# A change to a kernel

A Trainium2 kernel in Tile for eight cores. Each change is traced through the code before it is run; then its result is given, and at the end why.

## The inputs

From the reference program:

~~~python
kernel_name = 'mk_adj_resnorm_d4_adj_r2_ce3f48'
~~~

The reference program's inputs, by name, type and shape, before any split over the cores:

~~~text
x: bfloat16 [5120, 64]
adj: bfloat16 [5120, 5120]
L0_gnn_W_u: bfloat16 [64, 64]
L0_gnn_diag_u: bfloat16 [2048]
L0_gnn_par_u: bfloat16 [2]
L0_gnn_W_i: bfloat16 [64, 64]
L0_gnn_diag_i: bfloat16 [3072]
L0_gnn_par_i: bfloat16 [2]
L0_gnn_ln_gamma: bfloat16 [64]
L0_gnn_ln_beta: bfloat16 [64]
L2_gnn_W: bfloat16 [128, 64]
L2_gnn_b: bfloat16 [64]
L3_gnn_weight: bfloat16 [4, 64, 64]
L3_gnn_bias: bfloat16 [64]
~~~

## The kernel

This version passes the check below.

~~~python
from contextlib import ExitStack
import numpy as np
import ml_dtypes
import concourse.bass as bass
import concourse.tile as tile
from concourse import mybir
from concourse.masks import make_identity
BF = mybir.dt.bfloat16
F32 = mybir.dt.float32
ALU = mybir.AluOpType
ACTF = mybir.ActivationFunctionType
AX = mybir.AxisListType
ENG = mybir.EngineType
P = 128
NR = 8
MC = 5
F = 64
NPAN = 5
GROUPS = [list(range(8))]
LN_EPS = 1e-5
def input_shard_spec():
    c8 = ("core_a", "core_b", "hbm")
    return {"x": (c8, None), "adj": (c8, None)}
def _select_table():
    t = np.zeros((8, 40, 10), np.float32)
    for c in range(8):
        for m in range(5):
            q = c * 5 + m
            t[c, q, m if q < 16 else 5 + m] = 1.0
    return t.astype(ml_dtypes.bfloat16)
HOP = 0.13
PEHOP = 0.2
GATE = (15, 19)
LOADED = 23.06
HB = {0: (0, 0), 1: (1, 0), 2: (1, 1), 3: (2, 0), 4: (3, 0)}
HN = {0: 1, 1: 2, 2: 1, 3: 1}
class Order:
    def __init__(self, rings):
        self.free = {"pe": 0.0, "dve": 0.0, "act": 0.0, "pool": 0.0}
        self.done = {}
        self.waiting = {}
        self.ready = []
        self.count = 0
        self.rings = {tag: (n, []) for tag, n in rings.items()}
        self.wire = 0.0
        self.kind = None
    def add(self, key, eng, fn, deps=(), prio=0.0, at=0.0, slot=None, rel=None):
        deps = [d if isinstance(d, tuple) and len(d) == 2 and isinstance(d[1], float) else (d, None) for d in deps]
        t = dict(key=key, eng=eng, fn=fn, prio=(prio, self.count), at=at, slot=slot, rel=rel, left=0)
        self.count += 1
        for d, lat in deps:
            if d in self.done:
                self._arrive(t, d, lat)
            else:
                t["left"] += 1
                self.waiting.setdefault(d, []).append((t, lat))
        if not t["left"]:
            self.ready.append(t)
    def _arrive(self, t, d, lat):
        when, src = self.done[d]
        if lat is None:
            lat = 0.0 if src == "net" else PEHOP if "pe" in (src, t["eng"][0][0]) and not src == t["eng"][0][0] else HOP
            if src == "pe" and t["eng"][0][0] == "pe":
                lat = 0.0
        t["at"] = max(t["at"], when + lat)
    def _finish(self, key, when, src):
        self.done[key] = (when, src)
        for t, lat in self.waiting.pop(key, ()):
            self._arrive(t, key, lat)
            t["left"] -= 1
            if not t["left"]:
                self.ready.append(t)
    def run(self):
        while self.ready:
            cands = {}
            for t in self.ready:
                at = t["at"]
                if t["slot"]:
                    n, ring = self.rings[t["slot"]]
                    if len(ring) >= n:
                        if ring[-n] not in self.done:
                            continue
                        at = max(at, self.done[ring[-n]][0] + PEHOP)
                for e, dur in t["eng"]:
                    cands.setdefault(e, []).append((max(at, self.free[e]), t["prio"], dur, e, t))
            best = None
            for e, cs in cands.items():
                c = min(cs, key=lambda c: c[:2])
                if e == "pool":
                    c = min((d for d in cs if d[0] <= c[0] + 0.2), key=lambda c: (c[1], c[0]))
                if e in ("dve", "act"):
                    c = min((d for d in cs if d[0] <= c[0] + 0.3 * c[2]), key=lambda c: (c[1], c[0]))
                if best is None or c[:3] < best[:3]:
                    best = c
            start, _, dur, e, t = best
            if e == "pe":
                kind = t["slot"] == "q"
                dur += 0.11 * (kind != self.kind)
                self.kind = kind
                if start - self.free["pe"] > 0.3:
                    self.idle(int((16 if start < 9 else 15) * (start - self.free["pe"])))
            self.ready.remove(t)
            if t["slot"]:
                self.rings[t["slot"]][1].append(t["rel"])
            if len(t["eng"]) > 1:
                t["fn"](e)
            else:
                t["fn"]()
            self.free[e] = start + dur
            if e == "pool":
                go = max(start + 0.38, self.wire, min(LOADED, start + 4.2))
                self.wire = go + 0.364
                self._finish(t["key"], self.wire + 0.32, "net")
            else:
                self._finish(t["key"], start + dur, e)
        assert not self.waiting, list(self.waiting)[:5]
def kernel(tc, ins, outs):
    nc = tc.nc
    x, adj, out = ins["x"], ins["adj"], outs[0]
    table = nc.inline_tensor(_select_table(), name="chunk_select")
    with (
        tc.sbuf_pool(name="big", bufs=1) as big,
        tc.sbuf_pool(name="const", bufs=1) as cst,
        ExitStack() as late_pools,
        tc.manual_schedule(engines={ENG.PE, ENG.DVE, ENG.Activation, ENG.Pool, ENG.SP}),
    ):
        V, S, T = nc.vector, nc.scalar, nc.tensor
        early_pools = ExitStack()
        pacc = early_pools.enter_context(tc.psum_pool(name="pacc", bufs=1))
        ptr = early_pools.enter_context(tc.psum_pool(name="ptr", bufs=1))
        pz = early_pools.enter_context(tc.psum_pool(name="pz", bufs=1))
        pools = {}
        rings = {"tr": 3, "z": 1, "q": 3}
        turns = dict.fromkeys(rings, 0)
        def turn(tag, shape, dt, name):
            turns[tag] += 1
            pool = ptr if tag == "tr" else pz if tag == "z" else late("q")
            return pool.tile(shape, dt, name=name, tag=f"{tag}{turns[tag] % rings[tag]}")
        def late(which):
            if not pools:
                early_pools.close()
                pools["q"] = late_pools.enter_context(tc.psum_pool(name="psmall", bufs=1, reuse_waits="tile"))
                pools["acc"] = late_pools.enter_context(tc.psum_pool(name="pstage", bufs=1, reuse_waits="tile"))
            return pools[which]
        def sb(name, shape, dt=F32):
            return cst.tile(shape, dt, name=name)
        ident = sb("ident", [P, P], BF)
        make_identity(nc, ident[:])
        warm = sb("warm", [P, F], BF)
        V.memset(warm[:], 0.0)
        xb = sb("xb", [P, MC, F], BF)
        nc.sync.dma_start(out=xb[:], in_=x[:, :].rearrange("(m p) f -> p m f", p=P))
        wui = sb("wui", [F, 2, F], BF)
        d40 = sb("d40", [40, P], BF)
        par = sb("par", [P, 4], BF)
        nc.sync.dma_start(out=wui[:, 0, :], in_=ins["L0_gnn_W_u"][:, :])
        nc.gpsimd.dma_start(out=wui[:, 1, :], in_=ins["L0_gnn_W_i"][:, :])
        nc.gpsimd.dma_start(out=d40[0:16, :], in_=ins["L0_gnn_diag_u"][:].rearrange("(q p) -> q p", p=P))
        nc.gpsimd.dma_start(out=d40[16:40, :], in_=ins["L0_gnn_diag_i"][:].rearrange("(q p) -> q p", p=P))
        nc.sync.dma_start(out=par[:, 0:2], in_=ins["L0_gnn_par_u"][:].partition_broadcast(P))
        pid = S.partition_id()
        sel = sb("sel", [40, 10], BF)
        S.dma_start(out=sel[:], in_=table[bass.ds(pid, 1), :, :].rearrange("a q m -> (a q) m"))
        S.dma_start(out=par[:, 2:4], in_=ins["L0_gnn_par_i"][:].partition_broadcast(P))
        S.preload_act_table(ACTF.Sqrt)
        anat = {}
        gam = sb("gam", [P, F + 1], BF)
        vecs = sb("vecs", [P, 3, F], BF)
        for p in range(NPAN):
            for m in range(MC):
                t = big.tile([P, 1024], BF, name=f"an{p}_{m}")
                nc.sync.dma_start(out=t[:], in_=adj[m * P:(m + 1) * P, p * 1024:(p + 1) * 1024])
                anat[p, m] = t
            if p == 1:
                nc.sync.dma_start(out=gam[:, 0:F], in_=ins["L0_gnn_ln_gamma"][:].partition_broadcast(P))
                nc.sync.dma_start(out=vecs[:, 0, :], in_=ins["L0_gnn_ln_beta"][:].partition_broadcast(P))
        V.memset(gam[:, F:F + 1], 1.0)
        bet, b2v, b3v = (vecs[:, i, :] for i in range(3))
        w2 = sb("w2", [F, 2, F], BF)
        w3r = sb("w3r", [F, 4, F], BF)
        def late_loads(after):
            for dst, src in (
                (b2v, ins["L2_gnn_b"][:].partition_broadcast(P)),
                (b3v, ins["L3_gnn_bias"][:].partition_broadcast(P)),
                (w2[:, 0, :], ins["L2_gnn_W"][64:128, :]),
                (w2[:, 1, :], ins["L2_gnn_W"][0:64, :]),
                (w3r[:], ins["L3_gnn_weight"][:, :, :].rearrange("k i o -> i k o")),
            ):
                load = nc.sync.dma_start(out=dst, in_=src)
                tc.add_manual_dep(load.ins, after.ins.name, mybir.DependencyInfo(mybir.DependencyClass.Sync, mybir.DependencyReason.DATA), reason="late load")
        epsc, onec = sb("epsc", [P, 1]), sb("onec", [P, 1])
        V.memset(epsc[:], LN_EPS)
        V.memset(onec[:], 1.0)
        zg = [sb(f"zg{p}", [P, NR, 80], BF) for p in range(NPAN)]
        for t in zg:
            V.memset(t[:, :, 64:65], 1.0)
        zr = [sb(f"zr{p}", [P, NR, F], BF) for p in range(NPAN)]
        rw = sb("rw", [F, 3, F], BF)
        V.tensor_scalar(rw[:, 0, :], ident[0:64, 0:64], -1.0 / 64, None, ALU.add)
        cen = rw[:, 0, :]
        STAGES = ("x1", "y", "b3", "b2", "b1")
        ev = {(s, m): sb(f"ev_{s}{m}", [P, NR, F], BF) for s in STAGES for m in range(MC)}
        ev.update({("o", m): sb(f"ev_o{m}", [P, NR * F], BF) for m in range(MC)})
        shared = [t[:] for t in zg] + [t[:] for t in zr] + [t[:] for t in ev.values()]
        with tc.collective(replica_groups=GROUPS, shared_outs=shared, sems=2 * NPAN + 6 * MC) as cc:
            sems = list(cc.sems)
            od = Order(rings)
            def broadcast(dst, src, **pattern):
                s = sems.pop(0)
                inc = cc.remote_dma_broadcast_einops(dst, src, remote_sem=s, **pattern)
                cc.wait_inc(s, inc, acquire=[dst])
            def gather(key, dst, src, dep, prio):
                od.add(key, [("pool", 0.06)], lambda: broadcast(dst, src, repeat="R p f -> S p R f"), [dep], prio)
            def vec(key, dur, fn, deps, prio, at=0.0):
                od.add(key, [("dve", dur)], fn, deps, prio, at)
            def act(key, dur, fn, deps, prio, at=0.0):
                od.add(key, [("act", dur)], fn, deps, prio, at)
            wps = turn("tr", [F, F], F32, "wps")
            for _ in range(40):
                T.matmul(wps[:], lhsT=warm[:], rhs=warm[:], start=True, stop=True)
            od.free["pe"] = 2.5
            od.free["act"] = 3.5
            wm, pp, dsc = sb("wm", [F, 2]), sb("pp", [P, 2]), sb("dsc", [P, 2, MC])
            xt, e, et = sb("xt", [F, MC, P], BF), sb("e", [P, MC, F], BF), sb("et", [P, MC, F])
            ps = {}
            def emit_xt():
                ps["xt"] = turn("z", [F, MC, P], BF, "xtp")
                for m in range(MC):
                    T.transpose(ps["xt"][:, m, :], xb[:, m, :], ident[:])
            def emit_d():
                ps["d"] = turn("tr", [P, 10], F32, "dps")
                T.matmul(ps["d"][:], lhsT=d40[:], rhs=sel[:], start=True, stop=True)
            def emit_ep(i):
                ms = range(2 * i, min(2 * i + 2, MC))
                def f():
                    if i:
                        t = h_bank(1 + i)[:, 0:len(ms) * 3 * F].rearrange("p (m k f) -> p m k f", m=len(ms), k=3)
                    else:
                        t = turn("z", [P, 2, 3, F], F32, "ep0")
                    for j, m in enumerate(ms):
                        ps["e", m] = t[:, j, :, :]
                        T.matmul(t[:, j, :, :], lhsT=xt[:, m, :], rhs=rw[:], start=(j == 0), stop=(j == len(ms) - 1), skip_group_check=True)
                return f
            od.add("xtT", [("pe", 0.4)], emit_xt, prio=-5, at=2.5, slot="z", rel="xt")
            vec("xt", 0.4, lambda: V.tensor_copy(out=xt[:], in_=ps["xt"][:]), ["xtT"], -6)
            vec("wm", 0.14, lambda: V.tensor_reduce(wm[:], wui[:], AX.X, ALU.add), [], -5, at=3.0)
            vec("wc", 0.2, lambda: V.scalar_tensor_tensor(rw[:, 1:3, :], wm[:].unsqueeze(2).broadcast_to((F, 2, F)), -1.0 / 64, wui[:], ALU.mult, ALU.add), ["wm"], -5)
            vec("pp", 0.07, lambda: V.tensor_tensor(pp[:], par[:, 0:4:2], par[:, 1:4:2], ALU.mult), [], -5, at=4.1)
            for i in range(3):
                last = ("e", min(2 * i + 1, MC - 1))
                od.add(("ep", i), [("pe", 0.2)], emit_ep(i), ["xt", "wc"] + ["d"] * (i > 0), -5, slot=None if i else "z", rel=last)
            ex = sb("ex", [P, MC, F])
            for m in range(MC):
                act(("ex", m), 0.2, lambda m=m: S.copy(out=ex[:, m, :], in_=ps["e", m][:, 0, :]), [("ep", m // 2)], -5)
            od.add("d", [("pe", 0.06)], emit_d, [("ep", 0)], -4.5, at=4.4, slot="tr", rel="dsc1")
            for k in range(2):
                vec(f"dsc{k}", 0.13, lambda k=k: V.tensor_scalar(dsc[:, k, :], ps["d"][:, 5 * k:5 * k + 5], pp[:, k:k + 1], None, ALU.mult), ["d", "pp"], -5)
            for m in range(MC):
                vec(("et", m), 0.2, lambda m=m: V.scalar_tensor_tensor(et[:, m, :], ps["e", m][:, 1, :], dsc[:, 0, m:m + 1], ex[:, m, :], ALU.mult, ALU.add), ["dsc1", ("ex", m)], -4)
                vec(("e", m), 0.2, lambda m=m: V.scalar_tensor_tensor(e[:, m, :], ps["e", m][:, 2, :], dsc[:, 1, m:m + 1], et[:, m, :], ALU.mult, ALU.add), [("et", m)], -4)
            at, acc, seen = {}, {}, {}
            def flags(key, n):
                seen[key] = seen.get(key, 0) + 1
                return dict(start=seen[key] == 1, stop=seen[key] == n, skip_group_check=True)
            def h_bank(b):
                if b not in acc:
                    acc[b] = pacc.tile([P, 512], F32, name=f"acc_h{b}")
                return acc[b]
            def h_acc(o):
                b, j = HB[o]
                return b, h_bank(b)[:, j * 65:j * 65 + 65]
            def accumulator(s, o):
                if (s, o) not in acc:
                    acc[s, o] = late("acc").tile([P, F], F32, name=f"acc_{s}{o}", tag=f"acc{o}")
                return acc[s, o]
            def emit_t(p, m):
                def f():
                    tp = ps["T", p, m] = turn("tr", [P, 8, P], BF, f"tp{p}_{m}")
                    for b in range(8):
                        T.transpose(tp[:, b, :], anat[p, m][:, b * P:(b + 1) * P], ident[:])
                return f
            def emit_at(p, m):
                def f(eng):
                    t = at[p, m] = big.tile([P, 8, P], BF, name=f"at{p}_{m}")
                    if eng == "dve":
                        V.tensor_copy(out=t[:], in_=ps["T", p, m][:])
                    else:
                        S.copy(out=t[:], in_=ps["T", p, m][:])
                return f
            def emit_z(p, m):
                def f():
                    if ("z", p) not in ps:
                        ps["z", p] = turn("z", [P, NR, F], F32, f"zt{p}")
                    for b in range(8):
                        T.matmul(ps["z", p][:, b, :], lhsT=anat[p, m][:, b * P:(b + 1) * P], rhs=e[:, m, :], **flags(("z", p), 40))
                return f
            def emit_h(p, o):
                def f():
                    bank, a = h_acc(o)
                    for b in range(8):
                        T.matmul(a, lhsT=at[p, o][:, b, :], rhs=zg[p][:, b, 0:65], **flags(("h", bank), 40 * HN[bank]))
                return f
            zp, zm, gate = {}, {}, sb("gate", [1, 1], BF)
            for p in range(NPAN):
                for m in range(MC):
                    i = p * MC + m
                    arr = 4.5 + 0.795 * i + 0.2 * (i > 9)
                    od.add(("T", p, m), [("pe", 0.53)], emit_t(p, m), [("ep", 2)], prio=i + 0.5, at=arr, slot="tr", rel=("at", p, m))
                    od.add(("at", p, m), [("dve", 0.6), ("act", 0.9)], emit_at(p, m), [("T", p, m)], prio=i)
                    od.add(("z", p, m), [("pe", 0.265)], emit_z(p, m), [("e", m)], prio=i - 20, at=arr,
                           slot="z" if m == 0 else None, rel=("zp", p))
                    od.add(("h", p, m), [("pe", 0.265)], emit_h(p, m), [("at", p, m), ("zg", p)], prio=100 + m * NPAN + p)
                zp[p], zm[p] = sb(f"zp{p}", [P, NR, F], BF), sb(f"zm{p}", [P, F], BF)
                zdone = [("z", p, m) for m in range(MC)]
                def emit_zp(eng, p=p):
                    (V.tensor_copy if eng == "dve" else S.copy)(out=zp[p][:], in_=ps["z", p][:])
                def emit_zr(p=p):
                    if p < 2:
                        nc.gpsimd.tensor_copy(out=gate[:], in_=anat[GATE[p] // MC, GATE[p] % MC][0:1, 0:1])
                    broadcast(zr[p][:], zp[p][:], rearrange="R p S f -> S p R f")
                od.add(("zp", p), [("act", 0.5), ("dve", 0.6)], emit_zp, zdone, -3)
                od.add(("zr", p), [("pool", 0.06)], emit_zr, [("zp", p)], prio=-50, at=4.5 + 0.795 * (22 if p == 3 else GATE[min(p, 1)]))
                def reduce(p=p):
                    with nc.allow_low_precision("bf16 exchange operand"):
                        r = V.tensor_reduce(zm[p][:], zr[p][:].rearrange("p r f -> p f r"), AX.X, ALU.add)
                    if p == NPAN - 1:
                        late_loads(r)
                vec(("zm", p), 0.62, reduce, [("zr", p)], -3)
                gather(("zg", p), zg[p][:, :, 0:64], zm[p][:], ("zm", p), 0)
            xb2 = sb("xb2", [P, MC, F])
            bm, betc, b3c = sb("bm", [P, 2]), sb("betc", [P, F]), sb("b3c", [P, F])
            w3 = sb("w3", [F, 4, F], BF)
            cw3 = sb("cw3", [F, 4, F], BF)
            def emit_cp():
                ps["cp"] = turn("q", [F, 4, F], F32, "cp")
                T.matmul(ps["cp"][:], lhsT=cen, rhs=w3[:], start=True, stop=True)
            for i, (n, src, dst, at0, dep) in enumerate((("bet", bet, betc, 14.5, []), ("b3", b3v, b3c, 0.0, [(("zm", NPAN - 1), 4.0)]))):
                vec(n + "m", 0.14, lambda i=i, src=src: V.tensor_reduce(bm[:, i:i + 1], src, AX.X, ALU.add), dep, 90 + 200 * i, at=at0)
                vec(n + "c", 0.14, lambda i=i, src=src, dst=dst: V.scalar_tensor_tensor(dst[:], bm[:, i:i + 1].broadcast_to((P, F)), -1.0 / 64, src, ALU.mult, ALU.add), [n + "m"], 90 + 200 * i)
            vec("xb2", 0.4, lambda: V.scalar_tensor_tensor(xb2[:], ex[:], 2.0, betc[:].unsqueeze(1).broadcast_to((P, MC, F)), ALU.mult, ALU.add), ["betc"], 90)
            act("w3a", 0.2, lambda: S.copy(out=w3[:, 0, :], in_=w3r[:, 3, :]), [(("zm", NPAN - 1), 4.0)], 290)
            act("w3b", 0.2, lambda: S.copy(out=w3[:, 1, :], in_=w3r[:, 2, :]), [(("zm", NPAN - 1), 4.0)], 290)
            act("w3c", 0.2, lambda: S.copy(out=w3[:, 3, :], in_=w3r[:, 0, :]), [(("zm", NPAN - 1), 4.0)], 290)
            vec("w3d", 0.14, lambda: V.tensor_tensor(w3[:, 2, :], w3r[:, 1, :], w3r[:, 3, :], ALU.subtract), [(("zm", NPAN - 1), 4.0)], 290)
            wm3 = sb("wm3", [F, 4])
            od.add("cp", [("pe", 0.14)], emit_cp, ["w3a", "w3b", "w3c", "w3d", ("g", "x1", 3)], 200, slot="q", rel="cw3")
            vec("cwm", 0.33, lambda: V.tensor_reduce(wm3[:], ps["cp"][:], AX.X, ALU.add), ["cp"], 300)
            vec("cw3", 0.33, lambda: V.scalar_tensor_tensor(cw3[:], wm3[:].unsqueeze(2).broadcast_to((F, 4, F)), -1.0 / 64, ps["cp"][:], ALU.mult, ALU.add), ["cwm"], 300)
            rdeg = sb("rdeg", [P, MC])
            tdeg = sb("tdeg", [P, MC, F + 1])
            x1, x1p, x2, xa = sb("x1", [P, MC, F], BF), sb("x1p", [P, MC, F]), sb("x2", [P, MC, F]), sb("xa", [P, MC, F])
            u3, xw, fin = sb("u3", [P, MC, F], BF), sb("xw", [P, MC, 3, F]), sb("fin", [P, MC, F])
            finb = sb("finb", [P, MC, F], BF)
            def stats(key, o, u, dep, pr, eps=epsc[:], deps=[]):
                st, mv, sd = sb(f"{key}st{o}", [P, 6]), sb(f"{key}mv{o}", [P, 2]), sb(f"{key}sd{o}", [P, 1])
                vec((key + "st", o), 0.135, lambda: V.bn_stats(st[:], u), [dep], pr)
                vec((key + "mv", o), 0.075, lambda: V.bn_aggr(mv[:], st[:]), [(key + "st", o)], pr)
                act((key + "sd", o), 0.19, lambda: S.activation(sd[:], mv[:, 1:2], ACTF.Sqrt, bias=eps), [(key + "mv", o)] + deps, pr)
                vec((key + "rs", o), 0.075, lambda: V.reciprocal(sd[:], sd[:]), [(key + "sd", o)], pr)
                return mv[:, 0:1], sd[:]
            def through(key, o, srct, dep, rhs, width, pr, deps=[]):
                t = sb(f"{key}t{o}", [F, P], BF)
                def tr():
                    ps[key, "T", o] = turn("q", [F, P], BF, f"{key}tp{o}")
                    T.transpose(ps[key, "T", o][:], srct, ident[:])
                def cpy(eng):
                    (V.tensor_copy if eng == "dve" else S.copy)(out=t[:], in_=ps[key, "T", o][:])
                def mm():
                    ps[key, o] = turn("q", [P, width // F, F], F32, f"{key}p{o}")
                    T.matmul(ps[key, o][:], lhsT=t[:], rhs=rhs[:], start=True, stop=True)
                od.add((key + "T", o), [("pe", 0.07)], tr, [dep], pr, slot="q", rel=(key + "c", o))
                od.add((key + "c", o), [("act", 0.18), ("dve", 0.14)], cpy, [(key + "T", o)], pr)
                od.add((key + "mm", o), [("pe", width / 1950)], mm, [(key + "c", o)] + deps, pr, slot="q", rel=(key + "rel", o))
            def units_done(s, o):
                return [("h", p, m) for p in range(NPAN) for m in range(MC) if HB[m][0] == HB[o][0]] if s == "h" else [(s, o, k) for k in range(MC)]
            def epi0(o, pr):
                a = lambda: h_acc(o)[1]
                sq, var, sd, t, u = sb(f"sq{o}", [P, F]), sb(f"var{o}", [P, 1]), sb(f"sd0{o}", [P, 1]), tdeg[:, o, :], sb(f"u{o}", [P, F])
                act(("sq", o), 0.2, lambda: S.activation(sq[:], a()[:, 0:64], ACTF.Square, scale=0.125, accum_out=var[:]), units_done("h", o), pr)
                vec(("t", o), 0.135, lambda: V.tensor_tensor(t, a(), gam[:], ALU.mult), [("sq", m) for m in range(MC) if HB[m][0] == HB[o][0]], pr)
                act(("sd0", o), 0.19, lambda: S.activation(sd[:], var[:], ACTF.Sqrt, bias=epsc[:]), [("sq", o)], pr)
                en = sb(f"en0{o}", [P, 1])
                vec(("u0", o), 0.196, lambda: V.scalar_tensor_tensor(u[:], xb2[:, o, :], sd[:], t[:, 0:F], ALU.mult, ALU.add), [("sd0", o), ("t", o), "xb2"], pr)
                vec(("en0", o), 0.13, lambda: V.tensor_scalar(en[:], sd[:], sd[:], LN_EPS, ALU.mult, ALU.mult), [("sd0", o)], pr + 1)
                mean, rs = stats("l0", o, u[:], ("u0", o), pr, en[:], [("en0", o)])
                vec(("x1", o), 0.223, lambda: V.tensor_scalar(x1[:, o, :], u[:], mean, rs, ALU.subtract, ALU.mult), [("l0rs", o)], pr)
                gather(("g", "x1", o), ev["x1", o][:], x1[:, o, :], ("x1", o), pr)
                act(("x1p", o), 0.25, lambda: S.activation(x1p[:, o, :], x1[:, o, :], ACTF.Identity, scale=0.9, bias=onec[:]), [("x1", o)], pr + 60)
            yos = [sb(f"yo{o}", [P, F], BF) for o in range(MC)]
            def epi1(o, pr):
                a = lambda: acc["x1", o]
                j, os, u, us, c = sb(f"j1{o}", [P, F]), sb(f"os{o}", [P, 1]), sb(f"u1{o}", [P, F]), sb(f"us{o}", [P, 1]), sb(f"c{o}", [P, F], BF)
                vec(("os", o), 0.135, lambda: V.scalar_tensor_tensor(j[:], a()[:], -0.01, x1[:, o, :], ALU.mult, ALU.mult, accum_out=os[:]), units_done("x1", o), pr)
                act(("u1", o), 0.33, lambda: S.activation(u[:], x1p[:, o, :], ACTF.Identity, bias=os[:], accum_out=us[:]), [("os", o), ("x1p", o)], pr)
                vec(("c", o), 0.135, lambda: V.scalar_tensor_tensor(c[:], us[:].broadcast_to((P, F)), -1.0 / 64, u[:], ALU.mult, ALU.add), [("u1", o)], pr)
                j2, ssq, rs = sb(f"j1s{o}", [P, F]), sb(f"ssq{o}", [P, 1]), sb(f"l1rs{o}", [P, 1])
                through("y", o, c[:], ("c", o), w2, 128, pr)
                act(("l1sq", o), 0.24, lambda: S.activation(j2[:], c[:], ACTF.Square, scale=0.125, accum_out=ssq[:]), [("c", o)], pr + 1)
                act(("l1sd", o), 0.19, lambda: S.activation(rs[:], ssq[:], ACTF.Sqrt, bias=epsc[:]), [("l1sq", o)], pr + 1)
                vec(("l1rs", o), 0.075, lambda: V.reciprocal(rs[:], rs[:]), [("l1sd", o)], pr)
                yp = lambda k: ps["y", o][:, k, :]
                yo = yos[o]
                vec(("yo", o), 0.192, lambda: V.tensor_scalar(yo[:], yp(0), rs[:], None, ALU.mult), [("ymm", o), ("l1rs", o)], pr)
                gather(("g", "y", o), ev["y", o][:], yo[:], ("yo", o), pr)
                vec(("yrel", o), 0.196, lambda: V.scalar_tensor_tensor(xa[:, o, :], yp(1), rs[:], b2v, ALU.mult, ALU.add), [("yo", o)], pr + 5)
                act(("x2", o), 0.2, lambda: S.activation(x2[:, o, :], c[:], ACTF.Copy, scale=rs[:]), [("l1rs", o), ("c", o)], pr + 60)
            def epi2(o, pr):
                a = lambda: acc["y", o]
                zz, r, j, ss, bo = sb(f"zz{o}", [P, F]), sb(f"r{o}", [P, F]), sb(f"j2{o}", [P, F]), sb(f"ss{o}", [P, 1]), sb(f"bo3{o}", [P, F], BF)
                vec(("zz", o), 0.196, lambda: V.scalar_tensor_tensor(zz[:], a()[:], rdeg[:, o:o + 1], xa[:, o, :], ALU.mult, ALU.add), units_done("y", o) + [("yrel", o), "rdeg"], pr)
                vec(("ss", o), 0.135, lambda: V.scalar_tensor_tensor(j[:], zz[:], 0.0, zz[:], ALU.max, ALU.mult, accum_out=ss[:]), [("zz", o)], pr)
                act(("r", o), 0.147, lambda: S.activation(r[:], zz[:], ACTF.Relu), [("zz", o)], pr)
                act(("nr", o), 0.094, lambda: S.activation(ss[:], ss[:], ACTF.Sqrt), [("ss", o)], pr)
                vec(("nm", o), 0.07, lambda: V.tensor_scalar(ss[:], ss[:], 1e-12, None, ALU.max), [("nr", o)], pr)
                en = sb(f"en{o}", [P, 1])
                vec(("u3", o), 0.196, lambda: V.scalar_tensor_tensor(u3[:, o, :], x2[:, o, :], ss[:], r[:], ALU.mult, ALU.add), [("nm", o), ("r", o), ("x2", o)], pr)
                act(("en", o), 0.1, lambda: S.activation(en[:], ss[:], ACTF.Square, scale=LN_EPS ** 0.5), [("nm", o)], pr + 1)
                mean, rs = stats("l2", o, u3[:, o, :], ("u3", o), pr + 1, en[:], [("en", o)])
                through("b", o, u3[:, o, :], ("u3", o), cw3, 256, pr, ["cw3"])
                vec(("bo3", o), 0.192, lambda: V.tensor_scalar(bo[:], ps["b", o][:, 0, :], rs, None, ALU.mult), [("bmm", o), ("l2rs", o)], pr)
                gather(("g", "b3", o), ev["b3", o][:], bo[:], ("bo3", o), pr)
                act(("brel", o), 0.304, lambda: S.activation(xw[:, o, :, :], ps["b", o][:, 1:4, :], ACTF.Copy, scale=rs), [("bo3", o)], pr + 5)
                vec(("f0", o), 0.223, lambda: V.tensor_scalar(fin[:, o, :], u3[:, o, :], mean, rs, ALU.subtract, ALU.mult), [("l2rs", o), ("bo3", MC - 1)], pr + 150)
                vec(("f1", o), 0.135, lambda: V.tensor_tensor(fin[:, o, :], fin[:, o, :], xw[:, o, 2, :], ALU.add), [("f0", o), ("brel", o)], pr + 150)
                vec(("f2", o), 0.135, lambda: V.tensor_tensor(fin[:, o, :], fin[:, o, :], b3c[:], ALU.add), [("f1", o)], pr + 150)
            def epi34(s, nxt, o, pr):
                bo = sb(f"bo_{s}{o}", [P, F], BF)
                k = 0 if s == "b3" else 1
                vec((s, "bo", o), 0.196, lambda: V.scalar_tensor_tensor(bo[:], acc[s, o][:], 2.0, xw[:, o, k, :], ALU.mult, ALU.add), units_done(s, o) + [("brel", o)], pr)
                gather(("g", nxt, o), ev[nxt, o][:], bo[:], (s, "bo", o), pr)
                if s == "b3":
                    vec(("fin", o), 0.135, lambda: V.tensor_tensor(finb[:, o, :], fin[:, o, :], bo[:], ALU.subtract), [("f2", o), (s, "bo", o)], pr + 150)
            def epi5(o, pr):
                a, ob, sq, rs = lambda: acc["b1", o][:], sb(f"ob{o}", [P, F], BF), sb(f"sq5{o}", [P, F]), sb(f"rs5{o}", [P, 1])
                act(("sq5", o), 0.24, lambda: S.activation(sq[:], a(), ACTF.Square, scale=0.125, accum_out=rs[:]), units_done("b1", o), pr)
                act(("sd5", o), 0.19, lambda: S.activation(rs[:], rs[:], ACTF.Sqrt, bias=epsc[:]), [("sq5", o)], pr)
                vec(("rs5", o), 0.075, lambda: V.reciprocal(rs[:], rs[:]), [("sd5", o)], pr)
                vec(("ob", o), 0.192, lambda: V.tensor_scalar(ob[:], a(), rs[:], None, ALU.mult), [("rs5", o)], pr)
                def fin_out():
                    g = ev["o", o]
                    broadcast(g[:], ob[:], repeat="R (a b) f -> S (R a) (b f)", sizes=dict(b=8))
                    for m, eng in {2: (), 3: (), 4: ((3, S), (2, S), (4, nc.sync))}.get(o, ((o, nc.sync),)):
                        eng.dma_start(out=out[:, :].rearrange("(r m a b) f -> m r a (b f)", m=MC, a=16, b=8)[m], in_=ev["o", m][:])
                od.add(("g", "o", o), [("pool", 0.06)], fin_out, [("ob", o)], pr)
            def unit(s, o, k):
                def f():
                    a = accumulator(s, o)
                    if s == "b1" and k == MC - 1:
                        T.matmul(a[:], lhsT=ident[:], rhs=finb[:, o, :], **flags((s, o), 41))
                    for r in range(NR):
                        kc = r * MC + k
                        T.matmul(a[:], lhsT=at[kc // 8, o][:, kc % 8, :], rhs=ev[s, k][:, r, :], **flags((s, o), 41 if s in ("y", "b1") else 40))
                    if s == "y" and k == o:
                        T.matmul(a[:], lhsT=ident[:], rhs=yos[o][:], **flags((s, o), 41))
                return f
            for o in range(MC):
                epi0(o, 100 + o)
            vec("rd0", 0.07, lambda: V.tensor_scalar(rdeg[:], tdeg[:, :, F], 1.0, 1.0, ALU.add, ALU.max), [("x1", m) for m in range(MC)], 160)
            vec("rdeg", 0.08, lambda: V.reciprocal(rdeg[:], rdeg[:]), ["rd0"], 160)
            reads = {"x1": lambda o: [((n, m), -10.0) for n in ("t", "sq") for m in range(MC)], "y": lambda o: [("os", o)], "b3": lambda o: [("zz", o)],
                     "b2": lambda o: [("b3", "bo", o)], "b1": lambda o: [("b2", "bo", o)]}
            for i, s in enumerate(STAGES):
                base = 200 * (i + 1)
                for o in range(MC):
                    for k in range(MC):
                        prio = base + (20 + 5 * o + k if o > 2 else 9 + 2 * o + k if s == "x1" and k > 2 else k * 3 + o)
                        od.add((s, o, k), [("pe", 0.265)], unit(s, o, k), [("g", s, k)] + [("at", p, o) for p in range(NPAN)] + reads[s](o) + [("fin", o)] * (s == "b1" and k == MC - 1), prio)
                    pr = base - 50 + o
                    if s == "x1":
                        epi1(o, pr)
                    elif s == "y":
                        epi2(o, pr)
                    elif s == "b1":
                        epi5(o, pr)
                    else:
                        epi34(s, STAGES[i + 1], o, pr)
            def idle(n):
                if pools:
                    s = max((i for i, s in enumerate(STAGES) if ("g", s, 0) in od.done or (STAGES[max(i - 1, 0)], 0, MC - 1) in od.done), default=0)
                    s = STAGES[s]
                    if (s, 0) in seen or s == "x1" or not all(d in od.done for d in reads[s](0)):
                        return
                    t = accumulator(s, 0)
                elif ("h", 0) in seen:
                    return
                else:
                    t = h_acc(0)[1]
                for _ in range(n):
                    T.matmul(t[0:F, 0:F], lhsT=warm[:], rhs=warm[:], start=True, stop=True)
            od.idle = idle
            od.run()
~~~

## The check

Each version is built for the chip and then run in the instruction-level simulator with its race detector on. The run must end, and the outputs must be finite and agree with the reference within bounds. A version can fail by a data race, a semaphore race, a deadlock, NaN or inf, wrong values, a read of memory that it has not written, or a refusal by the build. The simulator fills memory that was never written with NaN and refuses most reads of bytes that still belong to an earlier tile. Tile gives a tile its slot at its first write; tiles of one tag take their slots in the order in which the code first writes them, while other ready work may be reordered; a deadlock over slots is found when the kernel is built.

## Change 1, to the kernel above

~~~diff
--- before.py
+++ after.py
@@ -43,7 +43,6 @@
         self.count = 0
         self.rings = {tag: (n, []) for tag, n in rings.items()}
         self.wire = 0.0
-        self.kind = None
     def add(self, key, eng, fn, deps=(), prio=0.0, at=0.0, slot=None, rel=None):
         deps = [d if isinstance(d, tuple) and len(d) == 2 and isinstance(d[1], float) else (d, None) for d in deps]
         t = dict(key=key, eng=eng, fn=fn, prio=(prio, self.count), at=at, slot=slot, rel=rel, left=0)
@@ -94,9 +93,6 @@
                     best = c
             start, _, dur, e, t = best
             if e == "pe":
-                kind = t["slot"] == "q"
-                dur += 0.11 * (kind != self.kind)
-                self.kind = kind
                 if start - self.free["pe"] > 0.3:
                     self.idle(int((16 if start < 9 else 15) * (start - self.free["pe"])))
             self.ready.remove(t)
@@ -176,14 +172,14 @@
                 nc.sync.dma_start(out=vecs[:, 0, :], in_=ins["L0_gnn_ln_beta"][:].partition_broadcast(P))
         V.memset(gam[:, F:F + 1], 1.0)
         bet, b2v, b3v = (vecs[:, i, :] for i in range(3))
-        w2 = sb("w2", [F, 2, F], BF)
+        w2 = sb("w2", [P, 2, F], BF)
         w3r = sb("w3r", [F, 4, F], BF)
         def late_loads(after):
             for dst, src in (
                 (b2v, ins["L2_gnn_b"][:].partition_broadcast(P)),
                 (b3v, ins["L3_gnn_bias"][:].partition_broadcast(P)),
-                (w2[:, 0, :], ins["L2_gnn_W"][64:128, :]),
-                (w2[:, 1, :], ins["L2_gnn_W"][0:64, :]),
+                (w2[0:F, 0, :], ins["L2_gnn_W"][64:128, :]),
+                (w2[0:F, 1, :], ins["L2_gnn_W"][0:64, :]),
                 (w3r[:], ins["L3_gnn_weight"][:, :, :].rearrange("k i o -> i k o")),
             ):
                 load = nc.sync.dma_start(out=dst, in_=src)
@@ -191,6 +187,11 @@
         epsc, onec = sb("epsc", [P, 1]), sb("onec", [P, 1])
         V.memset(epsc[:], LN_EPS)
         V.memset(onec[:], 1.0)
+        cpad, u3, cw3 = sb("cpad", [P, MC, P], BF), sb("upad", [P, MC, P], BF), sb("cw3", [P, 4, F], BF)
+        V.memset(cpad[:, :, F:P], 0.0)
+        V.memset(u3[:, :, F:P], 0.0)
+        V.memset(w2[F:P, :, :], 0.0)
+        V.memset(cw3[F:P, :, :], 0.0)
         zg = [sb(f"zg{p}", [P, NR, 80], BF) for p in range(NPAN)]
         for t in zg:
             V.memset(t[:, :, 64:65], 1.0)
@@ -330,7 +331,6 @@
             xb2 = sb("xb2", [P, MC, F])
             bm, betc, b3c = sb("bm", [P, 2]), sb("betc", [P, F]), sb("b3c", [P, F])
             w3 = sb("w3", [F, 4, F], BF)
-            cw3 = sb("cw3", [F, 4, F], BF)
             def emit_cp():
                 ps["cp"] = turn("q", [F, 4, F], F32, "cp")
                 T.matmul(ps["cp"][:], lhsT=cen, rhs=w3[:], start=True, stop=True)
@@ -345,11 +345,11 @@
             wm3 = sb("wm3", [F, 4])
             od.add("cp", [("pe", 0.14)], emit_cp, ["w3a", "w3b", "w3c", "w3d", ("g", "x1", 3)], 200, slot="q", rel="cw3")
             vec("cwm", 0.33, lambda: V.tensor_reduce(wm3[:], ps["cp"][:], AX.X, ALU.add), ["cp"], 300)
-            vec("cw3", 0.33, lambda: V.scalar_tensor_tensor(cw3[:], wm3[:].unsqueeze(2).broadcast_to((F, 4, F)), -1.0 / 64, ps["cp"][:], ALU.mult, ALU.add), ["cwm"], 300)
+            vec("cw3", 0.33, lambda: V.scalar_tensor_tensor(cw3[0:F, :, :], wm3[:].unsqueeze(2).broadcast_to((F, 4, F)), -1.0 / 64, ps["cp"][:], ALU.mult, ALU.add), ["cwm"], 300)
             rdeg = sb("rdeg", [P, MC])
             tdeg = sb("tdeg", [P, MC, F + 1])
             x1, x1p, x2, xa = sb("x1", [P, MC, F], BF), sb("x1p", [P, MC, F]), sb("x2", [P, MC, F]), sb("xa", [P, MC, F])
-            u3, xw, fin = sb("u3", [P, MC, F], BF), sb("xw", [P, MC, 3, F]), sb("fin", [P, MC, F])
+            xw, fin = sb("xw", [P, MC, 3, F]), sb("fin", [P, MC, F])
             finb = sb("finb", [P, MC, F], BF)
             def stats(key, o, u, dep, pr, eps=epsc[:], deps=[]):
                 st, mv, sd = sb(f"{key}st{o}", [P, 6]), sb(f"{key}mv{o}", [P, 2]), sb(f"{key}sd{o}", [P, 1])
@@ -359,9 +359,9 @@
                 vec((key + "rs", o), 0.075, lambda: V.reciprocal(sd[:], sd[:]), [(key + "sd", o)], pr)
                 return mv[:, 0:1], sd[:]
             def through(key, o, srct, dep, rhs, width, pr, deps=[]):
-                t = sb(f"{key}t{o}", [F, P], BF)
+                t = sb(f"{key}t{o}", [P, P], BF)
                 def tr():
-                    ps[key, "T", o] = turn("q", [F, P], BF, f"{key}tp{o}")
+                    ps[key, "T", o] = turn("q", [P, P], BF, f"{key}tp{o}")
                     T.transpose(ps[key, "T", o][:], srct, ident[:])
                 def cpy(eng):
                     (V.tensor_copy if eng == "dve" else S.copy)(out=t[:], in_=ps[key, "T", o][:])
@@ -389,13 +389,13 @@
             yos = [sb(f"yo{o}", [P, F], BF) for o in range(MC)]
             def epi1(o, pr):
                 a = lambda: acc["x1", o]
-                j, os, u, us, c = sb(f"j1{o}", [P, F]), sb(f"os{o}", [P, 1]), sb(f"u1{o}", [P, F]), sb(f"us{o}", [P, 1]), sb(f"c{o}", [P, F], BF)
+                j, os, u, us, c = sb(f"j1{o}", [P, F]), sb(f"os{o}", [P, 1]), sb(f"u1{o}", [P, F]), sb(f"us{o}", [P, 1]), cpad[:, o, 0:F]
                 vec(("os", o), 0.135, lambda: V.scalar_tensor_tensor(j[:], a()[:], -0.01, x1[:, o, :], ALU.mult, ALU.mult, accum_out=os[:]), units_done("x1", o), pr)
                 act(("u1", o), 0.33, lambda: S.activation(u[:], x1p[:, o, :], ACTF.Identity, bias=os[:], accum_out=us[:]), [("os", o), ("x1p", o)], pr)
-                vec(("c", o), 0.135, lambda: V.scalar_tensor_tensor(c[:], us[:].broadcast_to((P, F)), -1.0 / 64, u[:], ALU.mult, ALU.add), [("u1", o)], pr)
+                vec(("c", o), 0.135, lambda: V.scalar_tensor_tensor(c, us[:].broadcast_to((P, F)), -1.0 / 64, u[:], ALU.mult, ALU.add), [("u1", o)], pr)
                 j2, ssq, rs = sb(f"j1s{o}", [P, F]), sb(f"ssq{o}", [P, 1]), sb(f"l1rs{o}", [P, 1])
-                through("y", o, c[:], ("c", o), w2, 128, pr)
-                act(("l1sq", o), 0.24, lambda: S.activation(j2[:], c[:], ACTF.Square, scale=0.125, accum_out=ssq[:]), [("c", o)], pr + 1)
+                through("y", o, cpad[:, o, :], ("c", o), w2, 128, pr)
+                act(("l1sq", o), 0.24, lambda: S.activation(j2[:], c, ACTF.Square, scale=0.125, accum_out=ssq[:]), [("c", o)], pr + 1)
                 act(("l1sd", o), 0.19, lambda: S.activation(rs[:], ssq[:], ACTF.Sqrt, bias=epsc[:]), [("l1sq", o)], pr + 1)
                 vec(("l1rs", o), 0.075, lambda: V.reciprocal(rs[:], rs[:]), [("l1sd", o)], pr)
                 yp = lambda k: ps["y", o][:, k, :]
@@ -403,7 +403,7 @@
                 vec(("yo", o), 0.192, lambda: V.tensor_scalar(yo[:], yp(0), rs[:], None, ALU.mult), [("ymm", o), ("l1rs", o)], pr)
                 gather(("g", "y", o), ev["y", o][:], yo[:], ("yo", o), pr)
                 vec(("yrel", o), 0.196, lambda: V.scalar_tensor_tensor(xa[:, o, :], yp(1), rs[:], b2v, ALU.mult, ALU.add), [("yo", o)], pr + 5)
-                act(("x2", o), 0.2, lambda: S.activation(x2[:, o, :], c[:], ACTF.Copy, scale=rs[:]), [("l1rs", o), ("c", o)], pr + 60)
+                act(("x2", o), 0.2, lambda: S.activation(x2[:, o, :], c, ACTF.Copy, scale=rs[:]), [("l1rs", o), ("c", o)], pr + 60)
             def epi2(o, pr):
                 a = lambda: acc["y", o]
                 zz, r, j, ss, bo = sb(f"zz{o}", [P, F]), sb(f"r{o}", [P, F]), sb(f"j2{o}", [P, F]), sb(f"ss{o}", [P, 1]), sb(f"bo3{o}", [P, F], BF)
@@ -413,14 +413,14 @@
                 act(("nr", o), 0.094, lambda: S.activation(ss[:], ss[:], ACTF.Sqrt), [("ss", o)], pr)
                 vec(("nm", o), 0.07, lambda: V.tensor_scalar(ss[:], ss[:], 1e-12, None, ALU.max), [("nr", o)], pr)
                 en = sb(f"en{o}", [P, 1])
-                vec(("u3", o), 0.196, lambda: V.scalar_tensor_tensor(u3[:, o, :], x2[:, o, :], ss[:], r[:], ALU.mult, ALU.add), [("nm", o), ("r", o), ("x2", o)], pr)
+                vec(("u3", o), 0.196, lambda: V.scalar_tensor_tensor(u3[:, o, 0:F], x2[:, o, :], ss[:], r[:], ALU.mult, ALU.add), [("nm", o), ("r", o), ("x2", o)], pr)
                 act(("en", o), 0.1, lambda: S.activation(en[:], ss[:], ACTF.Square, scale=LN_EPS ** 0.5), [("nm", o)], pr + 1)
-                mean, rs = stats("l2", o, u3[:, o, :], ("u3", o), pr + 1, en[:], [("en", o)])
+                mean, rs = stats("l2", o, u3[:, o, 0:F], ("u3", o), pr + 1, en[:], [("en", o)])
                 through("b", o, u3[:, o, :], ("u3", o), cw3, 256, pr, ["cw3"])
                 vec(("bo3", o), 0.192, lambda: V.tensor_scalar(bo[:], ps["b", o][:, 0, :], rs, None, ALU.mult), [("bmm", o), ("l2rs", o)], pr)
                 gather(("g", "b3", o), ev["b3", o][:], bo[:], ("bo3", o), pr)
                 act(("brel", o), 0.304, lambda: S.activation(xw[:, o, :, :], ps["b", o][:, 1:4, :], ACTF.Copy, scale=rs), [("bo3", o)], pr + 5)
-                vec(("f0", o), 0.223, lambda: V.tensor_scalar(fin[:, o, :], u3[:, o, :], mean, rs, ALU.subtract, ALU.mult), [("l2rs", o), ("bo3", MC - 1)], pr + 150)
+                vec(("f0", o), 0.223, lambda: V.tensor_scalar(fin[:, o, :], u3[:, o, 0:F], mean, rs, ALU.subtract, ALU.mult), [("l2rs", o), ("bo3", MC - 1)], pr + 150)
                 vec(("f1", o), 0.135, lambda: V.tensor_tensor(fin[:, o, :], fin[:, o, :], xw[:, o, 2, :], ALU.add), [("f0", o), ("brel", o)], pr + 150)
                 vec(("f2", o), 0.135, lambda: V.tensor_tensor(fin[:, o, :], fin[:, o, :], b3c[:], ALU.add), [("f1", o)], pr + 150)
             def epi34(s, nxt, o, pr):
~~~

### Trace

1. The diff, in order.
 - `Order`: `self.kind` and the three lines adding 0.11 to a PE duration go. No buffer, but emission order may shift.
 - `w2` becomes `[P, 2, F]`; its two late DMAs target `w2[0:F, ...]`.
 - New `cpad` and `u3` (named "upad"), both `[P, MC, P]` BF, and `cw3` `[P, 4, F]`, moved up; four VectorE memsets zero the padding. The old `cw3` and `u3` allocations go.
 - `cw3` op writes `cw3[0:F, :, :]`.
 - `through`: `t` and its PSUM tile become `[P, P]`, still tag q.
 - `epi1`: `c = cpad[:, o, 0:F]`; uses drop `[:]`; the transpose source is `cpad[:, o, :]`.
 - `epi2`: `u3` accesses narrow to `0:F`, except the transpose source `u3[:, o, :]`.

2. Does any line still read `kind`? The only uses were `kind = t["slot"] == "q"`, the `dur +=` line and `self.kind = kind`; all three and the initialiser are gone. `start`, `dur`, `e`, `t` still come from `start, _, dur, e, t = best`. No name is left dangling.

3. Does the changed emission order break anything? Before the first q task every PE task had kind False, so only the very first PE task loses 0.11; later, switches between q tasks and units lose 0.11 each. A task is emitted only when its `deps` are in `done`, so the emitted streams still follow the dependencies, and Tile's waits point backwards in emission order. That gives no cycle.

4. Can the list scheduler stall, with `best` left None? That needs every ready task blocked on a ring. q has 3 slots. `yT` is released by `yc`, which needs only `yT`. `ymm` is released by `yrel`, which needs `yo`, which needs `ymm` and `l1rs`; neither needs a further q slot. `bT` is released by `bc`; `bmm` by `brel` through `bo3` and `l2rs`. `cp` is released by `cw3` through `cwm`. No holder waits for another q slot, whatever the durations. The ring drains.

5. Is pool closing order sensitive? `late` closes `early_pools` at the first q or acc request. x1 units list `reads["x1"]`, every `t` and `sq`, so all h banks are read in emission before `accumulator` runs. `cp` depends on `("g","x1",3)` and the w3 copies, not on `t(4)`. `_finish` for a pool task is at least 0.38 + 0.364 + 0.32 = 1.064 after its start, and `("x1", 3)` itself follows stats after `t(3)`; `cp` has prio 200 against 100 + o for `t` and `sq`. `t(4)` needs `sq(4)`, whose h units have prio up to 124. The removed 0.11 barely touches this phase: all its PE tasks were kind False. The order holds with its margin nearly unchanged.

6. Final stage: `fin_out` for o = 4 also stores `ev["o", 3]` and `ev["o", 2]`. Could 4 be emitted before 3? b1 units have prio 1000 + 35 + k for o = 3 and 1000 + 40 + k for o = 4, with shared `("g","b1",k)` inputs; the pool picks by prio 953 before 954 within 0.2. No q task belongs to b1, so the removed switch cost acts only through earlier arrivals. An inversion would need `fin` of 3 or the b2 read of 3 to trail those of 4 by a large amount, against priorities pr + 150 increasing with o. Not forced by code, but the ordering is favoured; residual risk only.

7. Semaphores: `sems.pop(0)` is called once per broadcast: zr 5, zg 5, then x1, y, b3, b2, b1, o at 5 each = 30, total 40 = `2 * NPAN + 6 * MC`. Each is used once, and each ev buffer receives one broadcast, so reordering creates no reuse.

8. Transpose shapes. `T.transpose(out[P,P], cpad[:, o, :], ident[:])`: input 128 partitions by 128 columns, output 128 by 128 bf16, 256 B per partition in one bank. Even unit-step runs, which the Trainium skill's PSUM page needs for a 2-byte transpose to land at its addresses. q tags stay three banks, plus acc0..acc4 five, 8 in all. `cpy` moves `[P,P]` to `[P,P]`.

9. Matmul shapes. y: `lhsT=t` [128,128], `rhs=w2[:]` [128, 2, 64], out `[P, 2, F]` fp32, 512 B. b: `cw3[:]` [128, 4, 64], out 1024 B. Contraction K is 128 on both operands, rows 64..127 contributing t row × zero.

10. Who writes every padding byte first? t rows 64..127 equal the transpose of columns 64..127 of `cpad[:, o, :]`, set by `V.memset(cpad[:, :, F:P], 0.0)` for o = 0..4; same for `u3`. w2 rows 64..127: `V.memset(w2[F:P, :, :], 0.0)`; rows 0..63 by the two late loads, k = 0 and k = 1. cw3 rows 64..127 by memset, rows 0..63 by the op "cw3", which `bmm` lists. So 0 × 0 and no NaN. The first half columns come from `("c", o)` and `("u3", o)`, both listed as deps of `yT` and `bT`.

11. Memset legality: output starts at partition 64 with 64 partitions, a quadrant start, bf16 in SBUF. They run on VectorE in emission order well before any use; PE reads of these tiles are tile-tracked. The DMAs into `w2[0:F]` share no bytes with the memset of rows 64..127. Nothing is unordered.

12. Does one shared `cpad` make a hazard that separate `c{o}` tiles lacked? Write of block o = 1 (columns 128..191 of the flat row) against a transpose read of block 0 (0..127): disjoint. If tracking is coarser, it only adds waits directed to earlier-emitted instructions. `c` is read by `l1sq`, `x2` and the transpose and written once per o, so no rewrite exists.

13. Remaining narrow operands: `bn_stats` reads `u3[:, o, 0:F]`, 64 columns, so padding zeros do not enter the mean; `l1sq` reads `c`, 64 columns; `f0` reads `0:F`. The `cw3` op has out, `wm3` broadcast and `cp` all [F, 4, F], with one PSUM input. `j, os, u, us, c` still unpacks five values.

14. SBUF growth: cpad 1280 B replaces five 128 B tiles, 640 B; upad 1280 B replaces 640 B; others keep bytes per partition. About 1.3 KB, against big's 100 KiB and tens of KiB of const: within the limit.

15. Weighing: the riskiest new access is the K = 128 matmul reading padding rows, closed by the four memsets and the `("c", o)`, `("u3", o)`, `cw3` dependencies. The small reordering risk of steps 5 and 6 is left as residue. The forecast is a pass.

Verdict before the run: it passes the check (chance of passing: 88 in 100).

### Result

The version passed the check.

## Why change 1 passed

A near version deadlocked:

~~~text
concourse.bass_interp.DeadlockException: Deadlock detected!
Tile u3_358 (needed by I-1297, InstTensorScalarPtr from kernel.py::383) is waiting for a slot of tag 'u3' (without tag= or offset=, a tile's tag is its name) of pool 'const' (bufs=1); all of that tag's slots are held by u3_196.
If the tiles on a line above must be live at the same time, raise bufs= for their tag or give some of them another tag.
Core 0, ins I-1301, InstTensorScalarPtr from kernel.py::384 deadlocked waiting for instruction I-1297, InstTensorScalarPtr from kernel.py::383 to start in instruction I-1301
[cut]
~~~

From that version to this one:

~~~diff
--- before.py
+++ after.py
@@ -188,5 +188,5 @@
         V.memset(epsc[:], LN_EPS)
         V.memset(onec[:], 1.0)
-        cpad, u3, cw3 = sb("cpad", [P, MC, P], BF), sb("u3", [P, MC, P], BF), sb("cw3", [P, 4, F], BF)
+        cpad, u3, cw3 = sb("cpad", [P, MC, P], BF), sb("upad", [P, MC, P], BF), sb("cw3", [P, 4, F], BF)
         V.memset(cpad[:, :, F:P], 0.0)
         V.memset(u3[:, :, F:P], 0.0)
~~~

`sb` passes only a name, and the message says that without tag= "a tile's tag is its name", in pool 'const' with bufs=1. `epi0` allocates `sb(f"u{o}", [P, F])`, which for o = 3 is also 'u3'. That was harmless in the starting kernel: the big `u3` was first written by `("u3", o)` in `epi2`, after epi0's tile had its last read in `("x1", 3)`, so the two took the one slot in turn.

The change adds `V.memset(u3[:, :, F:P], 0.0)` before `od.run()` emits anything, so under the tag 'u3' the big tile takes its slot at the start and keeps it to its last reads, the `b` transposes and `f0`. Those lie downstream of `("g", "x1", 3)`, which needs epi0's tile. The string "upad" gives the padded tile its own tag, and that keeps the order feasible.

The near version differs only in that string. Its message shows u3_358, needed by I-1297, waiting while "all of that tag's slots are held by u3_196": counted back from the hunk whose line 389 is `yos = ...`, line 383 is epi0's `("u0", o)` write, here for o = 3, and the only other tile named 'u3' is the memset's. The cycle is found at build, so there was no program. Zeroed padding on both operands keeps the K = 128 products finite and right. The rule comes from the message and the settled first-write rule.

On a chip. No chip run of this version is shown, and a pass in the simulator leaves that open.

The trace in hindsight. The verdict was reached without the deciding check: step 1 notes `u3 (named "upad")`, but no step compares the new names with the other strings given to `sb`. Step 3 is false in "Tile's waits point backwards in emission order. That gives no cycle": a wait for a slot is a wait for the holder's last reads, which may be emitted later, and the near version closed a cycle in that way. Step 4 treats only the q ring; step 15 ranks the padding read as riskiest, though the early memset under a tag was. Step 14 is false in "upad 1280 B replaces 640 B": the 'u3' slot, 640 B, was shared and stays at 256 B for epi0, so upad adds 896 B and total growth is 1536 B, not "about 1.3 KB". The conclusion on space stands. Steps 8 to 11 and 13 do close the padding values. The pass settles step 6's doubt about storing o = 3 late, and step 5's margin, for this schedule.

To carry over. When a tile's first write moves earlier in a kernel whose tags default to names, expand every f-string name in that pool and, with bufs=1, check that no other tile shares the tag while both must be live.
